# A change to a kernel

A Trainium2 kernel in Tile for eight cores. Each change is traced through the code before it is run; then its result is given, and at the end why.

## The inputs

From the reference program:

~~~python
kernel_name = 'mk_conv_seq_d2_conv_nchw256_r2_7018dc'
~~~

The reference program's inputs, by name, type and shape, before any split over the cores:

~~~text
x: bfloat16 [4, 128, 32, 32]
L0_conv_W_in1: bfloat16 [512, 128]
L0_conv_conv_w1: bfloat16 [256, 4]
L0_conv_conv_b1: bfloat16 [256]
L0_conv_W_x1: bfloat16 [40, 256]
L0_conv_W_dt1: bfloat16 [256, 8]
L0_conv_b_dt1: bfloat16 [256]
L0_conv_A_log1: bfloat16 [256, 16]
L0_conv_D_skip1: bfloat16 [256]
L0_conv_W_out1: bfloat16 [128, 256]
L0_conv_W_in2: bfloat16 [512, 128]
L0_conv_conv_w2: bfloat16 [256, 4]
L0_conv_conv_b2: bfloat16 [256]
L0_conv_W_x2: bfloat16 [40, 256]
L0_conv_W_dt2: bfloat16 [256, 8]
L0_conv_b_dt2: bfloat16 [256]
L0_conv_A_log2: bfloat16 [256, 16]
L0_conv_D_skip2: bfloat16 [256]
L0_conv_W_out2: bfloat16 [128, 256]
L1_conv_gamma0: bfloat16 [128]
L1_conv_beta0: bfloat16 [128]
L1_conv_w0: bfloat16 [128, 128, 3, 3]
L1_conv_gamma1: bfloat16 [128]
L1_conv_beta1: bfloat16 [128]
L1_conv_w1: bfloat16 [128, 128, 3, 3]
~~~

## The kernel

This version passes the check below.

~~~python
import numpy as np
import ml_dtypes
import concourse.bass as bass
import concourse.tile as tile
from concourse import mybir
from concourse.masks import make_identity
from concourse.replica_groups import PhysicalAddress, get_dma_mask_from_physical, logical_to_physical_core_id
BF = mybir.dt.bfloat16
F32 = mybir.dt.float32
ACT = mybir.ActivationFunctionType
ALU = mybir.AluOpType
G8 = [list(range(8))]
CORES = ("core_a", "core_b", "hbm")
def input_shard_spec():
    return {"x": (None, CORES, None, None)}
def kernel(tc, ins, outs):
    nc = tc.nc
    out = outs[0]
    PSUM = bass.MemoryType.PSUM
    bfnp = ml_dtypes.bfloat16
    rows = np.arange(128)
    mx_np = np.zeros((128, 2, 16, 16), np.float32)
    for r in range(128):
        mx_np[r, (r // 16) % 2, r % 16, :] = 1.0
    mx_np = mx_np.astype(bfnp)
    cm_np = np.zeros((128, 8), np.float32)
    cm_np[rows, rows // 16] = 1.0
    cm_np = cm_np.astype(bfnp)
    gm_np = np.zeros((128, 2, 4, 4, 4), np.float32)
    for lb in range(4):
        gm_np[rows, 0, lb, rows // 32, lb] = 1.0 / 4096.0
        gm_np[rows, 1, lb, rows // 32, lb] = -1.0 / 4096.0
    gm_np = gm_np.reshape(128, 128)
    hm_np = np.zeros((8, 128, 2), np.float32)
    for r in range(8):
        hm_np[r, :, 0] = 0.0 if r % 2 == 0 else 1.0
        hm_np[r, :, 1] = 1.0 if r % 2 == 0 else 0.0
    mx_d = nc.inline_tensor(mx_np.reshape(128, 512), name="mx_c")
    cm_d = nc.inline_tensor(cm_np, name="cm_c")
    gm_d = nc.inline_tensor(gm_np, name="gm_c")
    hm_d = nc.inline_tensor(hm_np, name="hm_c")
    with (
        tc.tile_pool(name="cst", bufs=1) as cst,
        tc.tile_pool(name="wk", bufs=1) as wk,
        tc.tile_pool(name="dr", bufs=1, space=bass.MemoryType.DRAM) as dr,
    ):
        pid_act = nc.scalar.partition_id()
        pid_dve = nc.vector.partition_id()
        ident = cst.tile([128, 128], BF, name="ident")
        make_identity(nc, ident[:])
        xtok = wk.tile([128, 4, 128], BF, name="xtok")
        win = [cst.tile([128, 4, 128], BF, name=f"win{m}") for m in range(2)]
        cw = [cst.tile([128, 2, 4], BF, name=f"cw{m}") for m in range(2)]
        cb = [cst.tile([128, 2], BF, name=f"cb{m}") for m in range(2)]
        wx = [cst.tile([40, 256], BF, name=f"wx{m}") for m in range(2)]
        wdt = [cst.tile([128, 2, 8], BF, name=f"wdt{m}") for m in range(2)]
        bdt = [cst.tile([128, 256], BF, name=f"bdt{m}") for m in range(2)]
        alog = [cst.tile([128, 2, 16], BF, name=f"alog{m}") for m in range(2)]
        dsk = [cst.tile([128, 2], BF, name=f"dsk{m}") for m in range(2)]
        wout = [cst.tile([128, 256], BF, name=f"wout{m}") for m in range(2)]
        cwt = [cst.tile([128, 1152], BF, name=f"cwt{i}") for i in range(2)]
        mx = cst.tile([128, 2, 256], BF, name="mx")
        cmk = cst.tile([128, 8], BF, name="cmk")
        gm = cst.tile([128, 2, 4, 16], F32, name="gm")
        hm = cst.tile([128, 2], F32, name="hm")
        gb = cst.tile([128, 4], BF, name="gb")
        def W(n, m):
            return ins[f"L0_conv_{n}{m + 1}"]
        nc.sync.dma_start(out=xtok[:], in_=ins["x"][:, :, :, :].rearrange("b c (t r) w -> (c t) b (r w)", t=8))
        for m in range(2):
            nc.sync.dma_start(out=cw[m][:], in_=W("conv_w", m)[:, :].rearrange("(p k) j -> p k j", k=2))
            nc.sync.dma_start(out=win[m][:].rearrange("p (h k) c -> p h k c", h=2), in_=W("W_in", m)[:, :].rearrange("(h p k) c -> p h k c", h=2, k=2))
            nc.gpsimd.dma_start(out=alog[m][:], in_=W("A_log", m)[:, :].rearrange("(p k) n -> p k n", k=2))
        for m in range(2):
            nc.sync.dma_start(out=wx[m][:], in_=W("W_x", m)[:, :])
            nc.sync.dma_start(out=wdt[m][:], in_=W("W_dt", m)[:, :].rearrange("(p k) r -> p k r", k=2))
            nc.gpsimd.dma_start(out=cb[m][:], in_=W("conv_b", m)[:].rearrange("(p k) -> p k", k=2))
        for m in range(2):
            nc.gpsimd.memset(bdt[m][:], 0.0)
            nc.sync.dma_start(out=bdt[m][0:1, :], in_=W("b_dt", m)[:].unsqueeze(0))
        nc.sync.dma_start(out=mx[:], in_=mx_d[:, :].rearrange("p (a f) -> p a f", a=2))
        nc.sync.dma_start(out=cmk[:], in_=cm_d[:, :])
        for m in range(2):
            nc.sync.dma_start(out=dsk[m][:], in_=W("D_skip", m)[:].rearrange("(p k) -> p k", k=2))
        for m in range(2):
            nc.sync.dma_start(out=wout[m][:], in_=W("W_out", m)[:, :])
        par = cst.tile([128, 2, 2, 2], F32, name="par")
        aexp = cst.tile([128, 2, 32], F32, name="aexp")
        arep = cst.tile([128, 2, 2, 8, 16], BF, name="arep")
        abc = cst.tile([128, 2, 256], BF, name="abc")
        cwf = cst.tile([128, 2, 8], F32, name="cwf")
        gbf = cst.tile([128, 4], F32, name="gbf")
        onesE = cst.tile([128, 128], F32, name="onesE")
        one1 = cst.tile([128, 128], BF, name="one1")
        xT = wk.tile([128, 560], BF, name="xT")
        xS = wk.tile([128, 4, 128], BF, name="xS")
        xP = wk.tile([128, 4, 2, 8, 8], BF, name="xP")
        xcY = wk.tile([128, 2, 2, 4, 2, 8, 8], BF, name="xcY")
        perm = cst.tile([128, 2, 8, 8], BF, name="perm")
        wcT = cst.tile([128, 2, 2, 4, 128], BF, name="wcT")
        wzT = cst.tile([128, 2, 2, 128], BF, name="wzT")
        wxT = cst.tile([128, 2, 2, 40], BF, name="wxT")
        wxC = cst.tile([128, 2, 2, 8, 16], BF, name="wxC")
        wdtT = cst.tile([8, 2, 2, 128], BF, name="wdtT")
        wdd = cst.tile([128, 2, 2, 2, 128], BF, name="wdd")
        woT = cst.tile([128, 2, 2, 128], BF, name="woT")
        diagD = cst.tile([128, 2, 2, 128], BF, name="diagD")
        diagC = wk.tile([128, 2, 2, 4, 128], BF, name="diagC")
        sgn = cst.tile([128, 2, 1152], BF, name="sgn")
        esum = cst.tile([128, 2], F32, name="esum")
        ejk = cst.tile([128, 128], F32, name="ejk")
        cT = cst.tile([128, 2, 9, 128], BF, name="cT")
        eb = cst.tile([128, 2], F32, name="eb")
        enE = cst.tile([128, 1], F32, name="enE")
        gam1 = cst.tile([128, 1], F32, name="gam1")
        xc = wk.tile([128, 2, 2, 512], BF, name="xc")
        zs = wk.tile([128, 2, 4, 256], BF, name="zs")
        dt = wk.tile([128, 2, 4, 256], BF, name="dt")
        uT = wk.tile([128, 2, 4, 256], BF, name="uT")
        bcT = wk.tile([128, 2, 4, 32], BF, name="bcT")
        bc2 = wk.tile([128, 2, 4, 16], F32, name="bc2")
        cbs = wk.tile([128, 2, 4], F32, name="cbs")
        dcb = wk.tile([128, 2, 4, 128], BF, name="dcb")
        zz = wk.tile([128, 2048], BF, name="zz")
        BM8 = {}
        BD = [dr.tile([2, 128, 2048], BF, name=f"bd{m}") for m in range(2)]
        cm = wk.tile([128, 2, 8, 4, 2, 4, 8], BF, name="cm")
        xs = wk.tile([128, 4, 128], BF, name="xs")
        st = wk.tile([128, 4, 2], F32, name="st")
        sqj = wk.tile([128, 128], F32, name="sqj")
        big = wk.tile([128, 4736], BF, name="big")
        s128 = wk.tile([128, 3], F32, name="s128")
        sall = wk.tile([128, 9, 4], F32, name="sall")
        fall = [wk.tile([128, 8, 256], BF, name=f"fall{i}") for i in range(2)]
        xpad = wk.tile([128, 36, 34], BF, name="xpad")
        ypad = wk.tile([128, 18, 34], BF, name="ypad")
        hmx = cst.tile([128, 2, 2, 32], BF, name="hmx")
        sm = cst.tile([128, 12], F32, name="sm")
        ep0 = cst.tile([16, 3], F32, name="ep0")
        mhalf = cst.tile([128, 1], F32, name="mhalf")
        s16 = cst.tile([16, 3], F32, name="s16")
        bns = cst.tile([128, 2, 6], F32, name="bns")
        sv = cst.tile([128, 4], F32, name="sv")
        sg = cst.tile([128, 4], F32, name="sg")
        hx = cst.tile([128, 2, 2, 32], BF, name="hx")
        hy = cst.tile([128, 2, 32], BF, name="hy")
        res = wk.tile([128, 512], BF, name="res")
        fo = wk.tile([128, 2, 256], BF, name="fo")
        dm = wk.tile([128, 512], BF, name="dm")
        AE = [wk.tile([128, 4, 512], BF, name=f"ae{m}") for m in range(2)]
        man = tc.manual_schedule()
        man.__enter__()
        nc.vector.memset(dm[:], 0.0)
        nc.vector.tensor_copy(ejk[:, 2:3], dm[:, bass.ds(pid_dve, 1)])
        nc.scalar.activation(ejk[:, 1:2], dm[:, bass.ds(pid_act, 1)], ACT.Copy)
        nc.scalar.activation(ejk[:, 0:1], dm[:, 0:1], ACT.Exp)
        nc.gpsimd.memset(xT[:, 0:48], 0.0)
        nc.gpsimd.memset(one1[:], 0.0)
        nc.gpsimd.memset(one1[0:1, :], 1.0)
        nc.vector.memset(zz[:], 0.0)
        for m in range(2):
            for i in range(2):
                nc.sync.dma_start(out=BD[m][i, :, :], in_=zz[:])
        nc.sync.dma_start(out=gm[:].rearrange("p a b c -> p (a b c)"), in_=gm_d[:, :])
        for i, nm in enumerate(["gamma0", "beta0", "gamma1", "beta1"]):
            nc.sync.dma_start(out=gb[:, i : i + 1], in_=ins["L1_conv_" + nm][:].unsqueeze(1))
        scp = tc.alloc_tile_pool(name="scp", bufs=1)
        AT = {}
        DD = {}
        MODE = ["S", "P"]
        def aload(m, lb, t0=0, t1=8):
            if (m, lb) not in AT:
                AT[m, lb] = scp.tile([128, 8, 512], BF, name=f"a{m}", tag=f"a{m}", bufs=3)
            a = AT[m, lb]
            nc.sync.dma_start(
                out=a[:, t0:t1, :].rearrange("p t f -> p (t f)"),
                in_=DD[m][lb, :, 2 * t0 : 2 * t1, :].rearrange("s a d -> s (a d)").unsqueeze(1).broadcast_to([8, 16, (t1 - t0) * 512]),
            )
        def amul(eng, m, lb, t0, t1):
            a = AT[m, lb][:, t0:t1, :].rearrange("p t (q d) -> p (t q) d", q=2)
            eng.tensor_tensor(a, a, abc[:, m, :].unsqueeze(1).broadcast_to([128, 2 * (t1 - t0), 256]), op=ALU.mult)
        def aexpo(m, lb, t0, t1):
            a = AT[m, lb][:, t0:t1, :]
            nc.scalar.activation(a, a, ACT.Exp)
        def bload(m, lb, t0=0, t1=8):
            if t0 == 0:
                BM8[m, lb] = scp.tile([128, 8, 256], BF, name=f"bm8{m}", tag=f"bm8{m}", bufs=2)
            nc.sync.dma_start(out=BM8[m, lb][:, t0:t1, :].rearrange("p t f -> p (t f)"), in_=BD[m][lb % 2, :, 256 * t0 : 256 * t1])
        def bwrite(m, lb):
            bdv = BD[m][:]
            nc.sync.dma_start(
                out=bass.AP(tensor=bdv.tensor, offset=bdv.offset + (lb % 2) * 128 * 2048, ap=[[2048 + 16, 128], [1, 16]]),
                in_=bcT[:, m, lb, 0:16],
            )
        with tc.tile_pool(name="ps", bufs=1, space=PSUM) as ps, tc.tile_pool(name="sc", bufs=1) as sc:
            turn = {"x": 0, "t": 0}
            PT = {}
            def xtag():
                turn["x"] += 1
                return f"h{turn['x'] % 2}"
            def ttag():
                turn["t"] += 1
                return ("tr", "o")[turn["t"] % 2]
            def warm(n, tr=False):
                wu = ps.tile([128, 512], F32, name="wu", tag="tr" if tr else xtag(), bufs=1 if tr else 2)
                for _ in range(n):
                    nc.tensor.matmul(wu[:], dm[:, 0:128], dm[:], start=True, stop=True)
            def px(m, k):
                p = ps.tile([128, 512], F32, name="px", tag=xtag(), bufs=2)
                for j in range(4):
                    nc.tensor.matmul(p[:], wcT[:, m, k, j, :], xT[:, j * 16 : j * 16 + 512], start=(j == 0), stop=(j == 3))
                nc.scalar.activation(xc[:, m, k, :], p[:], ACT.Silu, bias=par[:, m, 0, k : k + 1])
            def diagc(m):
                nc.vector.tensor_copy(cwf[:, m, :], cw[m][:].rearrange("p k j -> p (k j)"))
                for k in range(2):
                    for j in range(4):
                        if m == 0 and k == 1:
                            nc.scalar.activation(diagC[:, m, k, j, :], ident[:], ACT.Copy, scale=cwf[:, m, k * 4 + j : k * 4 + j + 1])
                        else:
                            nc.vector.tensor_scalar(diagC[:, m, k, j, :], ident[:], cwf[:, m, k * 4 + j : k * 4 + j + 1], None, op0=ALU.mult)
            def pw(m, k):
                p = ps.tile([128, 512], F32, name="pw", tag="y", bufs=2)
                nc.tensor.matmul(p[:], win[m][:, k, :], diagC[:, m, k, :, :].rearrange("p j c -> p (j c)"), start=True, stop=True)
                w = wcT[:, m, k, :, :].rearrange("p j c -> p (j c)")
                if m == 0:
                    nc.scalar.activation(w, p[:], ACT.Copy)
                else:
                    nc.vector.tensor_copy(w, p[:])
            def wdt_t(m):
                ptd = ps.tile([8, 2, 128], BF, name="ptd", tag=ttag(), bufs=1)
                for k in range(2):
                    nc.tensor.transpose(ptd[:, k, :], wdt[m][:, k, :], ident[:])
                nc.vector.tensor_copy(wdtT[:, m, :, :], ptd[:])
            def wx_t(m):
                ptx = ps.tile([128, 2, 40], BF, name="ptx", tag=ttag(), bufs=1)
                for k in range(2):
                    nc.tensor.transpose(ptx[:, k, :], wx[m][:, k:256:2], ident[0:40, 0:40])
                nc.vector.tensor_copy(wxT[:, m, :, :], ptx[:])
                nc.vector.tensor_copy(wxC[:, m, :, :, :], wxT[:, m, :, 24:40].unsqueeze(2).broadcast_to([128, 2, 8, 16]))
            def pdd(m):
                p = ps.tile([128, 512], F32, name="pdd", tag="y", bufs=2)
                for k in range(2):
                    nc.tensor.matmul(p[:, k * 256 : (k + 1) * 256], wx[m][0:8, k:256:2], wdtT[:, m, :, :].rearrange("r k d -> r (k d)"), start=True, stop=True)
                nc.vector.tensor_copy(wdd[:, m, :, :, :].rearrange("p a b d -> p (a b d)"), p[:])
            def a_rep(m):
                nc.gpsimd.tensor_scalar(
                    arep[:, m, :, :, :],
                    aexp[:, m, :].rearrange("p (k n) -> p k n", k=2).unsqueeze(2).broadcast_to([128, 2, 8, 16]),
                    -1.0,
                    None,
                    op0=ALU.mult,
                )
            def a_t(m):
                pta = ps.tile([128, 2, 128], BF, name="pta", tag=ttag(), bufs=1)
                for k in range(2):
                    nc.tensor.transpose(pta[:, k, :], arep[:, m, k, :, :].rearrange("p s n -> p (s n)"), ident[:])
                nc.vector.tensor_copy(abc[:, m, :], pta[:].rearrange("p k d -> p (k d)"))
            def wz_t(m):
                ptz = ps.tile([128, 2, 128], BF, name="ptz", tag=ttag(), bufs=1)
                for k in range(2):
                    nc.tensor.transpose(ptz[:, k, :], win[m][:, 2 + k, :], ident[:])
                nc.vector.tensor_copy(wzT[:, m, :, :], ptz[:])
            def pz(m, h):
                p = ps.tile([128, 2, 256], F32, name="pz", tag=xtag(), bufs=2)
                for i in range(2):
                    lb = 2 * h + i
                    nc.tensor.matmul(p[:, i, :], xP[:, lb, :, :, :].rearrange("c q t s -> c (q t s)"), wzT[:, m, :, :].rearrange("p k d -> p (k d)"), start=(i == 0), stop=(i == 1), skip_group_check=True)
                nc.scalar.activation(zs[:, m, 2 * h : 2 * h + 2, :], p[:], ACT.Silu)
            def xproj(m):
                pb = ps.tile([128, 4, 32], F32, name="pb", tag="y", bufs=2)
                for lb in range(4):
                    for k in range(2):
                        nc.tensor.matmul(pb[:, lb, :], xc[:, m, k, lb * 128 : (lb + 1) * 128], wxT[:, m, k, 8:40], start=(k == 0), stop=(k == 1))
                nc.vector.tensor_copy(bcT[:, m, :, :], pb[:])
            def cmask_pe(m):
                pr = ps.tile([128, 512], F32, name="pr", tag=ttag(), bufs=1)
                PT["c", m] = pr
                for k in range(2):
                    nc.tensor.matmul(pr[:], wxC[:, m, k, :, :].rearrange("p s n -> p (s n)"), xc[:, m, k, :], start=(k == 0), stop=(k == 1))
            def cmask(m):
                prv = PT["c", m][:].rearrange("p (l t q s) -> p l t q s", t=4, q=2, s=8)
                for tp in range(4):
                    nc.vector.tensor_tensor(
                        cm[:, m, :, tp, :, tp, :],
                        prv[:, :, tp, :, :],
                        cmk[:].unsqueeze(1).unsqueeze(1).broadcast_to([128, 8, 2, 8]),
                        op=ALU.mult,
                    )
            def xcy(m):
                for k in range(2):
                    for q in range(2):
                        nc.gpsimd.tensor_copy(
                            xcY[:, m, k, :, q, :, :],
                            xc[:, m, k, :].rearrange("c (a t q s) -> c a t q s", a=4, t=8, q=2)[:, :, :, q, :],
                        )
            def pdt(m, h):
                p = ps.tile([128, 2, 256], F32, name="pdt", tag=xtag(), bufs=2)
                nc.tensor.matmul(
                    p[:].rearrange("p i (k d) -> p i k d", k=2),
                    one1[:],
                    bdt[m][:].rearrange("a (d k) -> a k d", k=2).unsqueeze(1).broadcast_to([128, 2, 2, 128]),
                    start=True,
                    stop=False,
                    skip_group_check=True,
                )
                for i in range(2):
                    lb = 2 * h + i
                    for kk in range(2):
                        nc.tensor.matmul(
                            p[:, i, :],
                            xc[:, m, kk, lb * 128 : (lb + 1) * 128],
                            wdd[:, m, kk, :, :].rearrange("p k d -> p (k d)"),
                            start=False,
                            stop=(i == 1 and kk == 1),
                            skip_group_check=True,
                        )
                nc.scalar.activation(dt[:, m, 2 * h : 2 * h + 2, :], p[:], ACT.Softplus)
            def dwrite(m, lb):
                nc.sync.dma_start(out=DD[m][lb, :, :, :].rearrange("s a d -> a s d"), in_=dt[:, m, lb, :])
            def umul_pe(m, h):
                ptc = ps.tile([128, 2, 2, 128], BF, name="ptc", tag=ttag(), bufs=1)
                PT[m, h] = ptc
                for i in range(2):
                    for k in range(2):
                        lb = 2 * h + i
                        nc.tensor.transpose(ptc[:, i, k, :], xc[:, m, k, lb * 128 : (lb + 1) * 128], ident[:])
            def umul(m, h):
                nc.vector.tensor_tensor(
                    uT[:, m, 2 * h : 2 * h + 2, :],
                    dt[:, m, 2 * h : 2 * h + 2, :],
                    PT[m, h][:].rearrange("p a k d -> p a (k d)"),
                    op=ALU.mult,
                )
            def wo_pe(m):
                pto = ps.tile([128, 2, 128], BF, name="pto", tag=ttag(), bufs=1)
                PT["wo", m] = pto
                for k in range(2):
                    nc.tensor.transpose(pto[:, k, :], wout[m][:, k:256:2], ident[:])
            def wo_act(m):
                nc.scalar.activation(woT[:, m, :, :], PT["wo", m][:], ACT.Copy)
            def early(m, t):
                early_pe(m, t)
                early_dve(m, t)
            def early_pe(m, t):
                pfd = ps.tile([128, 2, 256], F32, name="pfd", tag="y", bufs=2)
                j = t // 2
                for q in range(2):
                    nc.tensor.matmul(
                        pfd[:, q, :],
                        mx[32 * j : 32 * j + 32, t % 2, q * 128 : (q + 1) * 128],
                        dt[32 * j : 32 * j + 32, m, 0, :],
                        start=(q == 0),
                        stop=(q == 1),
                        skip_group_check=True,
                    )
                PT["e", m, t] = pfd
            def early_dve(m, t):
                pfd = PT["e", m, t]
                nc.vector.tensor_tensor(
                    AE[m][:, t, :].rearrange("p (q d) -> p q d", q=2),
                    pfd[:],
                    abc[:, m, :].unsqueeze(1).broadcast_to([128, 2, 256]),
                    op=ALU.mult,
                )
            def eexp(m, t):
                nc.scalar.activation(AE[m][:, t, :], AE[m][:, t, :], ACT.Exp)
            def dcbs(lb):
                for m in range(2):
                    if MODE[m] == "P":
                        nc.vector.tensor_scalar(dcb[:, m, lb, :], perm[:].rearrange("p q t s -> p (q t s)"), cbs[:, m, lb : lb + 1], None, op0=ALU.mult)
            for m in range(2):
                DD[m] = dr.tile([4, 8, 16, 256], BF, name=f"dd{m}")
            warm(5)
            diagc(0)
            for m in range(2):
                nc.scalar.activation(aexp[:, m, :], alog[m][:].rearrange("p k n -> p (k n)"), ACT.Exp)
            pxt = ps.tile([128, 4, 128], BF, name="pxt", tag=ttag(), bufs=1)
            for b in range(4):
                nc.tensor.transpose(pxt[:, b, :], xtok[:, b, :], ident[:])
            nc.vector.tensor_copy(
                xT[:, 48:560].rearrange("c (l g b) -> c b g l", g=4, b=4),
                pxt[:].rearrange("c b (g l) -> c b g l", g=4),
            )
            for q in range(2):
                nc.gpsimd.tensor_copy(
                    xP[:, :, q, :, :],
                    xT[:, 48:560].rearrange("c (a t q s) -> c a t q s", a=4, t=8, q=2)[:, :, :, q, :],
                )
            nc.vector.tensor_copy(par[:, 0, 0, :], cb[0][:])
            nc.vector.tensor_copy(par[:, 1, 0, :], cb[1][:])
            a_rep(0)
            a_rep(1)
            for m in range(2):
                nc.gpsimd.memset(cm[:, m, :, :, :, :, :], 0.0)
            for m in range(2):
                nc.gpsimd.tensor_copy(par[:, m, 1, :], dsk[m][:])
                for k in range(2):
                    nc.gpsimd.tensor_scalar(diagD[:, m, k, :], ident[:], par[:, m, 1, k : k + 1], None, op0=ALU.mult)
            big_ready = [nc.gpsimd.memset(big[:, 0:64], 0.0), nc.gpsimd.memset(big[:, 4160:4736], 0.0)]
            cc_open = tc.collective(replica_groups=G8, shared_outs=[big[:], s128[:], sall[:], fall[0][:], fall[1][:]], sems=5)
            cc = cc_open.__enter__()
            nc.gpsimd.tensor_copy(perm[:].rearrange("p q t s -> p t q s"), ident[:].rearrange("p (t q s) -> p t q s", t=8, q=2))
            pw(0, 0)
            wz_t(0)
            wz_t(1)
            pw(0, 1)
            nc.scalar.activation(ejk[:, 0:1], dm[:, 0:1], ACT.Silu)
            diagc(1)
            px(0, 0)
            pw(1, 0)
            px(0, 1)
            pw(1, 1)
            wdt_t(0)
            wdt_t(1)
            px(1, 0)
            wx_t(0)
            wx_t(1)
            px(1, 1)
            pdd(0)
            pdd(1)
            pz(0, 0)
            pz(0, 1)
            xproj(0)
            pz(1, 0)
            pz(1, 1)
            xproj(1)
            a_t(0)
            a_t(1)
            bwrite(0, 0)
            bwrite(1, 0)
            bwrite(0, 1)
            bwrite(1, 1)
            for m in range(2):
                if MODE[m] == "P":
                    nc.vector.tensor_tensor(bc2[:, m, :, :], bcT[:, m, :, 0:16], bcT[:, m, :, 16:32], op=ALU.mult)
                    nc.vector.tensor_reduce(cbs[:, m, :], bc2[:, m, :, :], axis=mybir.AxisListType.X, op=ALU.add)
            cmask_pe(0)
            cmask(0)
            dcbs(0)
            pdt(0, 0)
            pdt(1, 0)
            pdt(0, 1)
            pdt(1, 1)
            early(0, 1)
            eexp(0, 1)
            umul_pe(0, 0)
            umul(0, 0)
            early(1, 1)
            umul_pe(1, 0)
            umul(1, 0)
            nc.scalar.activation(ejk[:, 0:1], dm[:, 0:1], ACT.Exp)
            xcy(0)
            xcy(1)
            nc.gpsimd.tensor_copy(
                xS[:].rearrange("c a (s t) -> c a t s", t=8),
                xT[:, 48:560].rearrange("c (a t s) -> c a t s", a=4, t=8),
            )
            nc.gpsimd.memset(onesE[:], 1.0 / 147456.0)
            for m in range(2):
                dwrite(m, 0)
                bload(m, 0, 0, 4)
            for h in range(2):
                for m in range(2):
                    aload(m, 0, 4 + 2 * h, 6 + 2 * h)
            for m in range(2):
                dwrite(m, 1)
            for m in range(2):
                bload(m, 0, 4, 8)
            for m in range(2):
                aload(m, 1, 0, 4)
            for lb in (2, 3):
                for m in range(2):
                    dwrite(m, lb)
            for m in range(2):
                bload(m, 1)
            for m in range(2):
                aload(m, 1, 4, 8)
            H = {}
            Y = {}
            BT = {}
            def bmat(m, l, h, last):
                lb, t = l // 8, l % 8
                for q in range(2):
                    nc.tensor.matmul(
                        h[:, q * 256 : (q + 1) * 256],
                        BM8[m, lb][:, t, q * 128 : (q + 1) * 128],
                        uT[:, m, lb, :],
                        start=(q == 0),
                        stop=(last and q == 1),
                        skip_group_check=True,
                    )
            def bstep(m, l):
                if l > 31 or (MODE[m] == "P" and l > 30):
                    return
                h = ps.tile([128, 512], F32, name=f"h{m}", tag=f"h{m}", bufs=2)
                if MODE[m] == "P":
                    H[m, l] = h[:]
                    bmat(m, l, h, l == 0)
                else:
                    bmat(m, l, h, True)
                    bt = sc.tile([128, 512], BF, name=f"b{m}", tag=f"b{m}", bufs=8)
                    H[m, l] = bt[:]
                    nc.scalar.activation(bt[:], h[:], ACT.Copy)
            def av(m, l):
                lb, t = l // 8, l % 8
                return AE[m][:, t, :] if l < 4 else AT[m, lb][:, t, :]
            def mstep(m, l):
                a = av(m, l)
                nc.vector.tensor_tensor(a, a, H[m, l - 1], op=ALU.mult)
                if l < 31 and MODE[m] == "P":
                    nc.tensor.matmul(H[m, l], ident[:], a, start=False, stop=True, skip_group_check=True)
            def hstep(m, l):
                if MODE[m] == "S":
                    nc.vector.tensor_tensor(H[m, l], av(m, l), H[m, l], op=ALU.add)
            def ystep(m, l):
                lb, t = l // 8, l % 8
                if MODE[m] == "P":
                    if l == 0:
                        return
                    a = av(m, l)
                else:
                    a = H[m, l]
                for q in range(2):
                    g = 2 * q + t // 4
                    nc.tensor.matmul(
                        Y[lb][32 * g : 32 * g + 32, m, :],
                        cm[:, m, l // 4, t % 4, q, :, :].rearrange("p a s -> p (a s)"),
                        a[:, q * 256 : (q + 1) * 256],
                        start=False,
                        stop=(t == 7 and q == 1),
                        skip_group_check=True,
                        tile_position=(0, 32 * g),
                    )
            def yinit(lb):
                y = ps.tile([128, 2, 256], F32, name="y", tag="y", bufs=2)
                Y[lb] = y
                for m in range(2):
                    for k in range(2):
                        nc.tensor.matmul(y[:, m, k * 128 : (k + 1) * 128], xcY[:, m, k, lb, :, :, :].rearrange("d q t s -> d (q t s)"), diagD[:, m, k, :], start=(m == 0 and k == 0), stop=False, skip_group_check=True)
                    if MODE[m] == "P":
                        nc.tensor.matmul(y[:, m, :], dcb[:, m, lb, :], uT[:, m, lb, :], start=False, stop=False, skip_group_check=True)
            YGS = {}
            def op_gate(lb):
                yg = sc.tile([128, 4, 128], BF, name="yg", tag="yg", bufs=2)
                YGS[lb] = yg
                nc.vector.tensor_tensor(yg[:].rearrange("p (m k) d -> p m (k d)", m=2), Y[lb][:], zs[:, :, lb, :], op=ALU.mult)
            def op_trans(lb):
                pyt = ps.tile([128, 4, 128], BF, name="pyt", tag="tr", bufs=1)
                for i in range(4):
                    nc.tensor.transpose(pyt[:, i, :], YGS[lb][:, i, :], ident[:])
                PT["y", lb] = pyt
            def op_ygt(lb):
                pyt = PT["y", lb]
                ygT = sc.tile([128, 4, 128], BF, name="ygT", tag="ygT", bufs=2)
                nc.scalar.activation(
                    ygT[:].rearrange("p i (q s t) -> p (i q) t s", q=2, t=8),
                    pyt[:].rearrange("p i (q t s) -> p (i q) t s", q=2, t=8),
                    ACT.Copy,
                )
                YGS[lb] = ygT
            def op_out(lb):
                po = ps.tile([128, 128], F32, name="po", tag="o", bufs=1)
                nc.tensor.matmul(po[:], xS[:, lb, :], ident[:], start=True, stop=False)
                for i in range(4):
                    nc.tensor.matmul(po[:], YGS[lb][:, i, :], woT[:, i // 2, i % 2, :], start=False, stop=(i == 3))
                PT["o", lb] = po
            def op_send(lb):
                po = PT["o", lb]
                nc.scalar.activation(xs[:, lb, :], po[:], ACT.Copy, accum_out=st[:, lb, 0:1])
                incs.append(
                    cc.remote_dma_broadcast_einops(
                        big[lb::4, 64:4160].rearrange("p (b t f) -> p b t f", b=4, t=8),
                        xs[:, lb, :],
                        remote_sem=cc.sems[0],
                        repeat="R (g b t) f -> S (R g) b t f",
                        sizes={"b": 4, "t": 8},
                    )
                )
                nc.scalar.activation(sqj[:], po[:], ACT.Square, accum_out=st[:, lb, 1:2])
            def unit(U):
                r = U % 8
                return r % 2, 1 + U // 8, (r // 2) * 2, (r // 2) * 2 + 2
            def cv_sgn(eng, i, h):
                if h == 0:
                    eng.tensor_scalar(sgn[:, i, :], cwt[i][:], 3.0e38, 1.0, op0=ALU.mult, op1=ALU.min)
                else:
                    eng.tensor_scalar(sgn[:, i, :], sgn[:, i, :], -1.0, None, op0=ALU.max)
            def cv_trans(i, g):
                sv_ = sgn[:, i, :].rearrange("o (i a) -> o a i", a=9)
                pcw = ps.tile([128, 3, 128], BF, name="pcw", tag=f"h{g % 2}" if i == 0 else ("h1", "tr", "h1")[g], bufs=1 if i and g == 1 else 2)
                for j in range(3):
                    nc.tensor.transpose(pcw[:, j, :], sv_[:, g * 3 + j, :], ident[:])
                if g == 1:
                    nc.vector.tensor_copy(cT[:, i, g * 3 : g * 3 + 3, :], pcw[:])
                else:
                    nc.scalar.activation(cT[:, i, g * 3 : g * 3 + 3, :], pcw[:], ACT.Copy)
            PEE = {}
            def cv_mean_pe(i):
                sv_ = sgn[:, i, :].rearrange("o (i a) -> o a i", a=9)
                wv_ = cwt[i][:].rearrange("o (i a) -> o a i", a=9)
                pee = ps.tile([128, 128], F32, name="pee", tag=("o", "tr")[i], bufs=1)
                PEE[i] = pee
                for j in range(9):
                    nc.tensor.matmul(pee[:], sv_[:, j, :], wv_[:, j, :], start=(j == 0), stop=(j == 8))
            def cv_mean(i):
                nc.vector.scalar_tensor_tensor(ejk[:], PEE[i][:], 1.0, ident[:], op0=ALU.mult, op1=ALU.mult, accum_out=esum[:, i : i + 1])
            def cv_fin_pe():
                PEE[2] = ps.tile([128, 2], F32, name="pe", tag="o", bufs=1)
                nc.tensor.matmul(PEE[2][:], onesE[:], esum[:], start=True, stop=True)
            def cv_fin():
                nc.vector.tensor_copy(eb[:], PEE[2][:])
                nc.vector.tensor_scalar(enE[:], eb[:, 0:1], eb[:, 0:1], 1.0e-30, op0=ALU.mult, op1=ALU.max)
                nc.vector.reciprocal(enE[:], enE[:])
                nc.vector.tensor_scalar(sall[:, 8, 2:3], enE[:], 8.0e-5, None, op0=ALU.mult)
            dve_x = {l: [] for l in range(40)}
            pe_x = {l: [] for l in range(40)}
            act_x = {l: [] for l in range(40)}
            pool_x = {l: [] for l in range(40)}
            sp_x = {l: [] for l in range(40)}
            for t in (4, 6):
                pool_x[0].append(lambda t=t: amul(nc.gpsimd, 0, 0, t, t + 2))
                dve_x[t - 3].append(lambda t=t: amul(nc.vector, 1, 0, t, t + 2))
                for m in range(2):
                    act_x[t - 2].append(lambda m=m, t=t: aexpo(m, 0, t, t + 2))
            for U in range(24):
                u = unit(U)
                if U in (2, 5, 7, 10, 13, 18, 21):
                    dve_x[U + 3].append(lambda u=u: amul(nc.vector, *u))
                else:
                    pool_x[max(U - 1, 0)].append(lambda u=u: amul(nc.gpsimd, *u))
                act_x[U + 5].append(lambda u=u: aexpo(*u))
            for lb in range(3):
                l0 = 8 * lb + 8
                dve_x[l0].append(lambda lb=lb: op_gate(lb))
                pe_x[l0 + 1].append(lambda lb=lb: op_trans(lb))
                act_x[l0 + 2].append(lambda lb=lb: op_ygt(lb))
                pe_x[l0 + 3].append(lambda lb=lb: op_out(lb))
                act_x[l0 + 4].append(lambda lb=lb: op_send(lb))
                pe_x[l0 - 2].append(lambda lb=lb: yinit(lb + 1))
            for m in range(2):
                sp_x[1].append(lambda m=m: aload(m, 2))
                sp_x[9].append(lambda m=m: aload(m, 3))
                for lb in (2, 3):
                    sp_x[7 * lb - 7].append(lambda m=m, lb=lb: bwrite(m, lb))
                for lb in (2, 3):
                    sp_x[8 * lb - 8].append(lambda m=m, lb=lb: bload(m, lb))
                sp_x[17].append(lambda m=m: nc.sync.dma_start(out=cwt[m][:], in_=ins[f"L1_conv_w{m}"][:, :, :, :].rearrange("o i a b -> o (i a b)")))
            for h in range(2):
                pool_x[26 + h].append(lambda h=h: cv_sgn(nc.gpsimd, 0, h))
            pool_x[30].append(lambda: [nc.gpsimd.memset(fall[0][:], 0.0), nc.gpsimd.memset(fall[1][:], 0.0)])
            pool_x[24].append(lambda: [nc.gpsimd.memset(xpad[:], 0.0), nc.gpsimd.memset(ypad[:], 0.0)])
            def small_prep():
                nc.gpsimd.tensor_copy(gbf[:], gb[:])
                nc.gpsimd.memset(ep0[:], 0.0)
                nc.gpsimd.memset(ep0[:, 1:2], 1e-5)
                nc.gpsimd.memset(mhalf[:], -0.5)
                nc.gpsimd.memset(sall[:, 8, :], 0.0)
                nc.gpsimd.tensor_scalar(gam1[:], gbf[:, 2:3], 8.0**0.5, None, op0=ALU.mult)
                nc.gpsimd.tensor_copy(hmx[:].rearrange("p a b w -> p a (b w)"), hm[:].unsqueeze(2).broadcast_to([128, 2, 64]))
            def hm_load():
                pid_pool = nc.gpsimd.partition_id()
                nc.gpsimd.dma_start(out=hm[:], in_=hm_d[bass.ds(pid_pool, 1), :, :].rearrange("a p f -> (a p) f"))
            pool_x[23].append(hm_load)
            pool_x[25].append(small_prep)
            for m in range(2):
                pe_x[7].append(lambda m=m: umul_pe(m, 1))
                dve_x[9 + m].append(lambda m=m: umul(m, 1))
                pe_x[5].append(lambda m=m: wo_pe(m))
                act_x[6 + m].append(lambda m=m: wo_act(m))
            for lb in range(1, 4):
                dve_x[max(1, 8 * lb - 4)].insert(0, lambda lb=lb: dcbs(lb))
            pe_x[2].append(lambda: [ystep(m, l) for l in range(3) for m in range(2)])
            def run(q, l):
                for f in q[l]:
                    f()
            incs = []
            if True:
                early(0, 2)
                early(1, 2)
                bstep(0, 0)
                bstep(1, 0)
                eexp(1, 1)
                bstep(0, 1)
                bstep(1, 1)
                eexp(0, 2)
                eexp(1, 2)
                for m in range(2):
                    early_pe(m, 3)
                cmask_pe(1)
                run(pool_x, 0)
                for l in range(1, 32):
                    mstep(0, l)
                    mstep(1, l)
                    if l == 1:
                        for m in range(2):
                            early_dve(m, 3)
                        bstep(0, 2)
                        for m in range(2):
                            eexp(m, 3)
                        cmask(1)
                        bstep(0, 3)
                        yinit(0)
                    run(act_x, l)
                    hstep(0, l)
                    run(dve_x, l)
                    bstep(1, l + 1)
                    bstep(0, l + 3)
                    if l > 2:
                        for m in range(2):
                            ystep(m, l)
                    run(pe_x, l)
                    run(pool_x, l)
                    run(sp_x, l)
                yg = sc.tile([128, 4, 128], BF, name="yg", tag="yg", bufs=2)
                ygT = sc.tile([128, 4, 128], BF, name="ygT", tag="ygT", bufs=2)
                for m in (1, 0):
                    nc.vector.tensor_tensor(yg[:, 2 * m : 2 * m + 2, :].rearrange("p k d -> p (k d)"), Y[3][:, m, :], zs[:, m, 3, :], op=ALU.mult)
                for m in (1, 0):
                    pyt = ps.tile([128, 2, 128], BF, name="pyt", tag="tr" if m else "o", bufs=1)
                    for k in range(2):
                        nc.tensor.transpose(pyt[:, k, :], yg[:, 2 * m + k, :], ident[:])
                    o_ = ygT[:, 2 * m : 2 * m + 2, :].rearrange("p i (q s t) -> p (i q) t s", q=2, t=8)
                    i_ = pyt[:].rearrange("p i (q t s) -> p (i q) t s", q=2, t=8)
                    if m:
                        nc.scalar.activation(o_, i_, ACT.Copy)
                    else:
                        nc.vector.tensor_copy(o_, i_)
                YGS[3] = ygT
                op_out(3)
                op_send(3)
                pst = ps.tile([16, 3], F32, name="pst", tag="y", bufs=2)
                for lb in range(3):
                    nc.tensor.matmul(pst[:, 0:2], gm[:, 0, lb, :], st[:, lb, :], start=(lb == 0), stop=False, skip_group_check=True)
                    nc.tensor.matmul(pst[:, 2:3], gm[:, 1, lb, :], st[:, lb, 0:1], start=False, stop=False, skip_group_check=True)
                cv_trans(0, 0)
                cv_trans(0, 1)
                nc.tensor.matmul(pst[:, 0:2], gm[:, 0, 3, :], st[:, 3, :], start=False, stop=False, skip_group_check=True)
                nc.tensor.matmul(pst[:, 2:3], gm[:, 1, 3, :], st[:, 3, 0:1], start=False, stop=True, skip_group_check=True)
                nc.vector.tensor_tensor(s16[:], pst[:], ep0[:], op=ALU.add)
                inc1 = cc.remote_dma_broadcast_einops(s128[:], s16[:], remote_sem=cc.sems[1], repeat="R p f -> S (R p) f")
                cc.wait_inc(cc.sems[0], sum(incs), acquire=[big[:]])
                cc.wait_inc(cc.sems[1], inc1, acquire=[s128[:]])
                for h in range(2):
                    cv_sgn(nc.vector, 1, h)
                cv_trans(0, 2)
                cv_mean_pe(0)
                cv_mean_pe(1)
                def warm2(n):
                    wu = ps.tile([128, 512], F32, name="wu", tag="y", bufs=2)
                    for _ in range(n):
                        nc.tensor.matmul(wu[:], dm[:, 0:128], dm[:], start=True, stop=True)
                warm2(4)
                nc.vector.scalar_tensor_tensor(sm[:, 0:1], s128[:, 2:3], s128[:, 0:1], s128[:, 1:2], op0=ALU.mult, op1=ALU.add)
                nc.gpsimd.tensor_tensor(sm[:, 1:2], sm[:, 0:1], mhalf[:], op=ALU.pow)
                nc.vector.tensor_tensor(sm[:, 2:3], s128[:, 2:3], gbf[:, 0:1], op=ALU.mult)
                nc.vector.tensor_tensor(sm[:, 3:4], sm[:, 1:2], gbf[:, 0:1], op=ALU.mult)
                nc.vector.scalar_tensor_tensor(sm[:, 4:5], sm[:, 2:3], sm[:, 1:2], gbf[:, 1:2], op0=ALU.mult, op1=ALU.add)
                sc0, bi0 = sm[:, 3:4], sm[:, 4:5]
                for r0, r1 in ((2, 13), (13, 18)):
                    nc.scalar.activation(
                        xpad[:, r0:r1, 1:33],
                        big[:, bass.ds(pid_act * 512 + 32 * r0, 32 * (r1 - r0))].rearrange("p (r w) -> p r w", w=32),
                        ACT.Relu,
                        bias=bi0,
                        scale=sc0,
                    )
                halo = big[:, bass.ds(pid_dve * 512, 1152)].rearrange("p (g r w) -> p g r w", g=2, w=32)[:, :, 0:2, :]
                nc.vector.tensor_scalar(hx[:], halo, sc0, bi0, op0=ALU.mult, op1=ALU.add)
                for g in range(2):
                    nc.vector.scalar_tensor_tensor(xpad[:, 18 * g : 18 * g + 2, 1:33], hx[:, g, :, :], 0.0, hmx[:, g, :, :], op0=ALU.max, op1=ALU.mult)
                nc.vector.tensor_copy(res[:], big[:, bass.ds(pid_dve * 512 + 64, 512)])
                cv_mean(0)
                cv_mean(1)
                pc1 = []
                for i, (r0, r1) in enumerate(((0, 10), (10, 16))):
                    p = ps.tile([128, r1 - r0, 32], F32, name="pc1", tag="h0", bufs=2)
                    pc1.append(p)
                    for j in range(9):
                        dy, dx = j // 3, j % 3
                        nc.tensor.matmul(p[:], cT[:, 0, j, :], xpad[:, r0 + 1 + dy : r1 + 1 + dy, dx : dx + 32], start=(j == 0), stop=(j == 8))
                    nc.vector.bn_stats(bns[:, i, :], p[:].rearrange("p r w -> p (r w)"))
                cv_fin_pe()
                pch = ps.tile([128, 2, 32], F32, name="pch", tag="h1", bufs=2)
                for j in range(9):
                    dy, dx = j // 3, j % 3
                    nc.tensor.matmul(pch[:], cT[:, 0, j, :], xpad[:, dy : dy + 18 : 17, dx : dx + 32], start=(j == 0), stop=(j == 8))
                nc.vector.bn_aggr(sv[:, 0:2], bns[:])
                nc.vector.scalar_tensor_tensor(sv[:, 2:3], sv[:, 0:1], sv[:, 0:1], sv[:, 1:2], op0=ALU.mult, op1=ALU.add)
                nc.vector.tensor_scalar(sv[:, 3:4], sv[:, 0:1], -0.125, None, op0=ALU.mult)
                inc2 = cc.remote_dma_broadcast_einops(sall[:, 0:8, :], sv[:], remote_sem=cc.sems[2], repeat="R p f -> S p R f")
                cc.wait_inc(cc.sems[2], inc2, acquire=[sall[:]])
                cv_fin()
                for g in range(3):
                    cv_trans(1, g)
                warm2(8)
                nc.vector.tensor_reduce(sg[:], sall[:].rearrange("p r f -> p f r"), axis=mybir.AxisListType.X, op=ALU.add)
                nc.vector.scalar_tensor_tensor(sm[:, 6:7], sg[:, 0:1], sg[:, 3:4], sg[:, 2:3], op0=ALU.mult, op1=ALU.add)
                nc.gpsimd.tensor_tensor(sm[:, 7:8], sm[:, 6:7], mhalf[:], op=ALU.pow)
                nc.vector.tensor_tensor(sm[:, 8:9], sg[:, 3:4], gam1[:], op=ALU.mult)
                nc.vector.tensor_tensor(sm[:, 9:10], sm[:, 7:8], gam1[:], op=ALU.mult)
                nc.vector.scalar_tensor_tensor(sm[:, 10:11], sm[:, 8:9], sm[:, 7:8], gbf[:, 3:4], op0=ALU.mult, op1=ALU.add)
                sc1, bi1 = sm[:, 9:10], sm[:, 10:11]
                for i, (r0, r1) in enumerate(((1, 11), (11, 17))):
                    nc.scalar.activation(ypad[:, r0:r1, 1:33], pc1[i][:], ACT.Relu, bias=bi1, scale=sc1)
                nc.vector.tensor_scalar(hy[:], pch[:], sc1, bi1, op0=ALU.mult, op1=ALU.add)
                nc.vector.scalar_tensor_tensor(ypad[:, 0:18:17, 1:33], hy[:], 0.0, hmx[:, :, 0, :], op0=ALU.max, op1=ALU.mult)
                for h in range(2):
                    pc2 = ps.tile([128, 8, 32], F32, name="pc2", tag="h1", bufs=2)
                    for j in range(9):
                        dy, dx = j // 3, j % 3
                        nc.tensor.matmul(pc2[:], cT[:, 1, j, :], ypad[:, 8 * h + dy : 8 * h + dy + 8, dx : dx + 32], start=(j == 0), stop=(j == 8))
                    nc.vector.scalar_tensor_tensor(fo[:, h, :], pc2[:].rearrange("p r w -> p (r w)"), eb[:, 1:2], res[:, 256 * h : 256 * h + 256], op0=ALU.mult, op1=ALU.add)
                ov = out[:, :, :, :].rearrange("b c (a h r) w -> h a c b (r w)", a=2, h=2)
                man.__exit__(None, None, None)
                for h in range(2):
                    nc.scalar.dma_start(out=ov[h, 0, :, 0:1, :], in_=fo[:, h : h + 1, :])
                    for arm in tc.SwitchCoreId([mybir.EngineType.Pool], n=512):
                        rank = arm.logical % 8
                        if rank == 0:
                            cc.wait_inc(cc.sems[3 + h], 7 * 8, acquire=[fall[h][:]])
                        else:
                            dst = PhysicalAddress.from_phys(
                                logical_to_physical_core_id(arm.logical - rank, arm.node_id_4), node_id=arm.node_id_4
                            )
                            mask, few = get_dma_mask_from_physical(arm.pa.phys, dst.phys), 0
                            while few.bit_count() < 8:
                                few |= mask & -mask
                                mask &= mask - 1
                            cc.remote_dma(
                                fall[h][:, rank, :],
                                fo[:, h, :],
                                remote_sem=cc.sems[3 + h],
                                pid=dst.pnc,
                                routing_id=dst.rid,
                                dma_engine_mask=few,
                            )
                    for a in range(2):
                        (nc.scalar if a else nc.sync).dma_start(out=ov[h, a, :, 1 - a :, :], in_=fall[h][:, 2 - a :: 2, :])
                cc_open.__exit__(None, None, None)
        scp.release()
~~~

## The check

Each version is built for the chip and then run in the instruction-level simulator with its race detector on. The run must end, and the outputs must be finite and agree with the reference within bounds. A version can fail by a data race, a semaphore race, a deadlock, NaN or inf, wrong values, a read of memory that it has not written, or a refusal by the build. The simulator fills memory that was never written with NaN and refuses most reads of bytes that still belong to an earlier tile. Tile gives a tile its slot at its first write; tiles of one tag take their slots in the order in which the code first writes them, while other ready work may be reordered; a deadlock over slots is found when the kernel is built. The race detector takes semaphore waits and drains, with what follows from them, as order. Queue order serves between TensorE's matmuls and transposes, except in the row-tile case below; on another engine it does not order a compute instruction's write after an earlier compute instruction's read, whatever the distance. It also counts as data races, when nothing orders them, two engines on one PSUM bank and 32-partition quadrant, reads included; two matmuls from different row tiles of one tiling mode into one bank and quadrant; and two Pool instructions in which different Q7 cores both read or both write the same 16 partitions, the cores being counted from each operand's start partition. A wait on an engine's compute instruction covers its earlier compute instructions. Most reads of SBUF or PSUM bytes last written under another tensor's name are refused, padding included.

## Change 1, to the kernel above

~~~diff
--- before.py
+++ after.py
@@ -397,7 +397,7 @@
                 for k in range(2):
                     nc.gpsimd.tensor_scalar(diagD[:, m, k, :], ident[:], par[:, m, 1, k : k + 1], None, op0=ALU.mult)
             big_ready = [nc.gpsimd.memset(big[:, 0:64], 0.0), nc.gpsimd.memset(big[:, 4160:4736], 0.0)]
-            cc_open = tc.collective(replica_groups=G8, shared_outs=[big[:], s128[:], sall[:], fall[0][:], fall[1][:]], sems=5)
+            cc_open = tc.collective(replica_groups=G8, shared_outs=[big[:], s128[:], sall[:], fall[0][:], fall[1][:]], sems=7)
             cc = cc_open.__enter__()
             nc.gpsimd.tensor_copy(perm[:].rearrange("p q t s -> p t q s"), ident[:].rearrange("p (t q s) -> p t q s", t=8, q=2))
             pw(0, 0)
@@ -830,10 +830,14 @@
                                 fall[h][:, rank, :],
                                 fo[:, h, :],
                                 remote_sem=cc.sems[3 + h],
+                                local_sem=cc.sems[5 + h],
                                 pid=dst.pnc,
                                 routing_id=dst.rid,
                                 dma_engine_mask=few,
                             )
+                            if h == 1:
+                                for i in range(2):
+                                    cc.wait_inc(cc.sems[5 + i], 8, acquire=[fall[i][:]])
                     for a in range(2):
                         (nc.scalar if a else nc.sync).dma_start(out=ov[h, a, :, 1 - a :, :], in_=fall[h][:, 2 - a :: 2, :])
                 cc_open.__exit__(None, None, None)
~~~

### Trace

1. Hunk 1 raises `sems=5` to `sems=7`, so `cc.sems[5]` and `cc.sems[6]` now exist; `shared_outs` is unchanged. Hunk 2 gives `cc.remote_dma` the operand `local_sem=cc.sems[5 + h]`. Hunk 2 also adds, in the sender branch at `h == 1` only, two Pool waits, on `sems[5]` and `sems[6]`, each for 8, acquiring `fall[0][:]` and `fall[1][:]`. No tile, tag, PSUM bank or shape changes.

2. Indices first. `5 + h` takes 5 and 6, and `5 + i` takes 5 and 6; with seven semaphores the last index is 6. Earlier uses are `sems[0]` (activations), `sems[1]` (s16 broadcast), `sems[2]` (sv broadcast) and `sems[3 + h]` = 3 and 4. Nothing else touches 5 or 6. The Trainium skill gives 256 hardware semaphores on the core, of which some are reserved, so two more are small. How many the collective may take is not printed.

3. Who increments? By `rank = arm.logical % 8`, seven arms of eight send. Rank 1, h=0: one DMA from `fo[:, 0, :]` to `fall[0][:, 1, :]` on core 0, local semaphore 5. Rank 1, h=1: one DMA, local semaphore 6. Ranks 4 and 7 do the same with their own slot. Each core's 5 and 6 therefore have exactly one DMA each. Could two DMAs in flight fill one count, the hazard the DMA page warns of? No: h=0 and h=1 use different semaphores.

4. Is 8 the right full count? `few` collects lowest bits until `few.bit_count()` reaches 8, so eight engines carry the DMA. The remote side waits `7 * 8`, which is eight per sender over seven senders, and that wait passes. The DMA page describes one strongly ordered +1 per participating engine for an ordinary DMA. A local count by the same engines gives 8. The printed lines do not show the builder's local increment; if it were larger, 8 would be a partial count, and if smaller a hang. The engine mask makes 8 the consistent reading.

5. Could a wait hang on a core that never sends? For rank 0 the `if` branch runs, and the new waits sit in the `else`. Core 0 waits only for 56 on `sems[3]` and then on `sems[4]`. Its 5 and 6 stay at zero and are never waited for.

6. Could a cycle form? On a sender the Pool order is: DMA h=0, then DMA h=1, then wait 5, wait 6. Both DMAs are issued before the first new wait. Neither needs core 0's wait to be met first; core 0's wait needs only the senders' arrivals. The h=1 DMA reads `fo[:, 1, :]`, written by the last vector operation, which does not depend on Pool's later waits. So every wait is met.

7. What does `acquire=[fall[i][:]]` do on a sender? Both tiles are in `shared_outs`, so they are legal there by the same list that serves core 0. Locally `fall` was zeroed at `pool_x[30]`, and nothing sends into a sender's copy. The h=0 output DMAs read `fall[0][:, 2 - a :: 2, :]` before the h=1 switch. If the acquire counts as a write of `fall[0]`, a later access after those reads has to be ordered. Tile traces it and supplies the semaphores. For h=1 the output DMAs read `fall[1]` after the switch, and dependency on the acquire merely delays them.

8. Could the output be changed? Nothing new writes data. Slots 1 to 7 on core 0 still come from seven senders, and slot 0 is not filled remotely; `ov[h, 0, :, 0:1, :]` is written from core 0's `fo`. For a=0 slots 2, 4, 6 and for a=1 slots 1, 3, 5, 7 are read, all unchanged. Senders' own copies hold the zeros as before.

9. Do the semaphores end safely? `cc_open.__exit__` follows the loop. If it clears semaphores, the senders have already waited for 5 and 6 in full, so an increment outstanding at the clear is excluded, given step 4.

10. Weighing: no place, new index or operand is seen to fail. The riskiest new access is the wait for 8 on `sems[5 + i]`, closed as far as the printed lines go by `while few.bit_count() < 8` and the matching `7 * 8`. The remaining risk is the builder's unseen increment for `local_sem`, a hang or semaphore race. A pass is expected.

Verdict before the run: it passes the check (chance of passing: 71 in 100).

### Result

The version passed the check.

## Why change 1 passed

A near version failed with a semaphore race:

~~~text
concourse.bass_interp.WorkerRaceCondition: Worker process crashed during simulation: 2 (exit code 1), 3 (exit code 1), 4 (exit code 1), 5 (exit code 1), 6 (exit code 1), 7 (exit code 1), 8 (exit code 1)
Worker 2 raised bass_rust.SemaphoreRace: Pool (I-5307) clears semaphore 106:collective_5_88 from 8 to 0 but is not ordered after these increments of it, which may then land after it:
Pool (I-1448) (incremented it to 8)
(The other workers' errors are in this exception's `raised`, and on stderr.)
~~~

From that version to this one:

~~~diff
--- before.py
+++ after.py
@@ -836,4 +836,7 @@
                                 dma_engine_mask=few,
                             )
+                            if h == 1:
+                                for i in range(2):
+                                    cc.wait_inc(cc.sems[5 + i], 8, acquire=[fall[i][:]])
                     for a in range(2):
                         (nc.scalar if a else nc.sync).dma_start(out=ov[h, a, :, 1 - a :, :], in_=fall[h][:, 2 - a :: 2, :])
~~~

The easiest break was the end of life of the two new semaphores. `local_sem=cc.sems[5 + h]` makes each sender's DMA raise one of them, and they are cleared later. The near version had the increments but no wait. Workers 2 to 8, seven of them and likely ranks 1 to 7, crashed; only worker 2's error is printed, and it is the race. Worker 2's text says Pool clears `collective_5_88` "from 8 to 0", not ordered after the increment to 8. That is likely `cc.sems[5]`; the text names no second semaphore.

The three lines that differ add, at `h == 1`, `cc.wait_inc(cc.sems[5 + i], 8, acquire=[fall[i][:]])` for both values of `i`. The deciding rule is that this call executes nothing itself, but declares a count. Later accesses of the acquired tile wait for it, and every announced count is waited for by the end of the kernel. `fall[1]` is read after the join by the output DMAs. `fall[0]` has no printed access after the declaration, so its count is waited for at the latest at the end of the kernel. The clear then follows the increments.

Rank 0 announces nothing in its arm for 5 or 6; the join pads it up to the other arms' 8, so nothing hangs there. The message's 8 also confirms the constant for the semaphore that it names.

On a chip. No chip run of this version is shown, and a pass in the simulator leaves that open.

The trace in hindsight. Step 9 decided it: the counts are met before the clear. Its mechanism was wrong, as was step 6's "On a sender the Pool order is: DMA h=0, then DMA h=1, then wait 5, wait 6": the calls put no wait on Pool, and step 1's "two Pool waits" errs likewise. Step 5's "never waited for" is false: the join pads rank 0 to 8, and the waits after the join, that of the `fall[1]` readers among them, hold there too. Step 3's "Each core's 5 and 6 therefore have exactly one DMA each" holds for seven cores; rank 0 sends none. Step 4 guessed the unseen local increment; the near version's message, "from 8 to 0", settles it for the semaphore it names, likely `cc.sems[5]`, and the pass fits 8 for both.

To carry over. When a remote DMA is given a new `local_sem`, check that its full count is waited for on the sending cores, for instance by being announced with a `cc.wait_inc` there, because the later clear must be ordered after those increments.
